# A change to a kernel

A Trainium2 kernel in raw Bass. Each change is traced through the code before it is run; then its result is given, and at the end why.

## The inputs

The reference program's inputs, by name, type and shape:

~~~text
L0_attn_a_x: float32 [16, 256, 128]
L0_attn_a_Wq: float32 [128, 128]
L0_attn_a_bq: float32 [128]
L0_attn_a_Wk: float32 [128, 128]
L0_attn_a_bk: float32 [128]
L0_attn_a_Wv: float32 [128, 128]
L0_attn_a_bv: float32 [128]
L0_attn_a_W1: float32 [128, 128]
L0_attn_a_b1: float32 [128]
L0_attn_a_W2: float32 [512, 128]
L0_attn_a_b2: float32 [512]
L0_attn_a_W3: float32 [128, 512]
L0_attn_a_b3: float32 [128]
L0_attn_b_Wq: float32 [128, 128]
L0_attn_b_bq: float32 [128]
L0_attn_b_Wk: float32 [2, 128, 128]
L0_attn_b_bk: float32 [2, 128]
L0_attn_b_Wv: float32 [2, 128, 128]
L0_attn_b_bv: float32 [2, 128]
L0_attn_b_Wo: float32 [128, 128]
L0_attn_b_bo: float32 [128]
L0_attn_b_ln_g: float32 [128]
L0_attn_b_ln_b: float32 [128]
L0_ffn_router_w: float32 [8, 128]
L0_ffn_w1: float32 [8, 512, 128]
L0_ffn_w2: float32 [8, 128, 512]
L1_attn_a_in_proj_w: float32 [512, 128]
L1_attn_a_conv_w: float32 [256, 1, 4]
L1_attn_a_x_proj_w: float32 [96, 256]
L1_attn_a_dt_proj_w: float32 [256, 64]
L1_attn_a_dt_proj_b: float32 [256]
L1_attn_a_A_log: float32 [256, 16]
L1_attn_a_D: float32 [256]
L1_attn_a_out_proj_w: float32 [128, 256]
L1_attn_b_W_qkv: float32 [128, 384]
L1_attn_b_W_proj: float32 [128, 128]
L1_attn_b_b_proj: float32 [128]
L1_attn_b_lambda_q1: float32 [4]
L1_attn_b_lambda_k1: float32 [4]
L1_attn_b_lambda_q2: float32 [4]
L1_attn_b_lambda_k2: float32 [4]
L1_attn_b_subln_w: float32 [8]
L1_ffn_Wg: float32 [128, 8]
L1_ffn_W1: float32 [8, 128, 256]
L1_ffn_W2: float32 [8, 256, 128]
L2_attn_a_W_in: float32 [512, 128]
L2_attn_a_W_x: float32 [34, 256]
L2_attn_a_W_dt: float32 [256, 1]
L2_attn_a_b_dt: float32 [256]
L2_attn_a_A_log: float32 [256, 16]
L2_attn_a_B_bias: float32 [16]
L2_attn_a_C_bias: float32 [16]
L2_attn_a_B_norm_w: float32 [16]
L2_attn_a_C_norm_w: float32 [16]
L2_attn_a_rope_freqs: float32 [8]
L2_attn_a_D: float32 [256]
L2_attn_a_W_out: float32 [128, 256]
L2_attn_b_W_Q: float32 [128, 1024]
L2_attn_b_W_K: float32 [128, 1024]
L2_attn_b_W_V: float32 [128, 1024]
L2_attn_b_gn_weight: float32 [128]
L2_attn_b_gn_bias: float32 [128]
L2_ffn_signatures_raw: float32 [64, 128]
L2_ffn_knot_values: float32 [8]
L2_ffn_temperature: float32 [1]
L2_ffn_compress_w1: float32 [128, 32]
L2_ffn_compress_b1: float32 [32]
L2_ffn_compress_w2: float32 [32, 2]
L2_ffn_compress_b2: float32 [2]
L2_ffn_spline_w1: float32 [64, 2, 16]
L2_ffn_spline_b1: float32 [64, 16]
L2_ffn_spline_w2: float32 [64, 16, 1]
L2_ffn_spline_b2: float32 [64, 1]
L2_ffn_directions: float32 [64, 128]
L2_ffn_norm_gamma: float32 [128]
L2_ffn_norm_beta: float32 [128]
L2_ffn_output_scale: float32 [1]
L3_attn_a_q_w: float32 [128, 128]
L3_attn_a_kv_w: float32 [16, 128]
L3_attn_a_proj_w: float32 [128, 128]
L3_attn_a_proj_b: float32 [128]
L3_attn_b_Wq: float32 [128, 128]
L3_attn_b_bq: float32 [128]
L3_attn_b_Wk: float32 [128, 128]
L3_attn_b_bk: float32 [128]
L3_attn_b_Wv: float32 [128, 128]
L3_attn_b_bv: float32 [128]
L3_attn_b_Wo: float32 [128, 128]
L3_attn_b_bo: float32 [128]
L3_attn_b_g1: float32 [128]
L3_attn_b_be1: float32 [128]
L3_attn_b_W1: float32 [128, 512]
L3_attn_b_b1: float32 [512]
L3_attn_b_W2: float32 [512, 128]
L3_attn_b_b2: float32 [128]
L3_attn_b_g2: float32 [128]
L3_attn_b_be2: float32 [128]
L3_ffn_router_w: float32 [8, 128]
L3_ffn_router_b: float32 [8]
L3_ffn_w1: float32 [8, 1024, 128]
L3_ffn_b1: float32 [8, 1024]
L3_ffn_w2: float32 [8, 128, 512]
L3_ffn_b2: float32 [8, 128]
~~~

## The kernel

This version passes the check below. Parts that the changes do not touch are left out, as marked.

~~~python
from contextlib import ExitStack
import numpy as np
import concourse.bass as bass
from concourse import mybir
F32 = mybir.dt.float32
BF16 = mybir.dt.bfloat16
U32 = mybir.dt.uint32
I32 = mybir.dt.int32
ALU = mybir.AluOpType
ACT = mybir.ActivationFunctionType
AX = mybir.AxisListType
P = 128
# ... lines 13 to 16 left out
GROUP = GT * P
GROUPS = TILES // GT
# ... lines 19 to 30 left out
    def sb(self, name, shape, dt=F32):
        return self.stack.enter_context(self.nc.sbuf_tensor(f"{self.name}_{name}", shape, dt))
# ... lines 33 to 60 left out
def load_all(nc, k, weights):
    NT, NC = 64, 8
    NS = NC + NT
    with Scope(nc, "load") as s:
# ... lines 65 to 84 left out
        def _(dve):
            nc.vector.memset(k.PICK[:], 0.0).then_inc(cleared, 1)
            nc.vector.memset(k.ones[:], 1.0)
# ... lines 88 to 255 left out
def keep_best_two(nc, dve, s, values, best, early, keep):
# ... lines 257 to 260 left out
    weight = early[:].rearrange("p (a e) -> p a e", a=1).to_broadcast([P, TILES, 8])
    def per_tile(buf):
        return buf[:].rearrange("p (t a) -> p t a", a=1).to_broadcast([P, TILES, 8])
# ... lines 264 to 280 left out
def softmax8(nc, k, name, top2_first, bias=None):
    with Scope(nc, name) as s:
# ... lines 283 to 290 left out
        def per_tile(ap):
            return ap.rearrange("p (t a) -> p t a", a=1).to_broadcast([P, TILES, 8])
        @block.vector
        def _(dve):
            if bias is not None:
                nc.vector.tensor_tensor(logits, logits, bias[:].rearrange("p (a e) -> p a e", a=1)
                                        .to_broadcast([P, TILES, 8]), ALU.add)
# ... lines 298 to 322 left out
def sparse_experts(nc, k, name, consts, choices, up_chunks, chunks, gated=False):
# ... lines 324 to 328 left out
    before, carry, carry8, steps, tile_no = (consts[f"c_{n}"] for n in ("before", "carry16", "carry8", "steps", "tile_no"))
    with Scope(nc, name) as s:
# ... lines 331 to 382 left out
        def _(dve):
# ... lines 384 to 390 left out
            counts = incl[:].rearrange("p h e t -> p (h e) t")[:, :, HT - 1:HT].to_broadcast([P, 16, HT])
            nc.vector.tensor_tensor(reach[:], counts, steps[:].rearrange("p (a n) -> p a n", a=1).to_broadcast([P, 16, HT]), ALU.is_gt)
# ... lines 393 to 404 left out
            nc.vector.tensor_tensor(by_expert, by_expert, base[:].rearrange("p (n a) -> p n a", a=1).to_broadcast([P, 16, HT]), ALU.add)
# ... lines 406 to 420 left out
            last_tile = ends[:].rearrange("p (h a e) -> p h a e", h=2, a=1)[:, :, :, 0:7].to_broadcast([P, 2, NH, 7])
            nc.vector.tensor_tensor(own[:], last_tile, tile_no[:, 0:NH].rearrange("p (h j e) -> p h j e", h=1, e=1).to_broadcast([P, 2, NH, 7]), ALU.is_le)
# ... lines 423 to 427 left out
            if choices == 2:
                for c, chosen in enumerate((low, high)):
                    nc.vector.tensor_tensor(hit[:], by_token, half_of(chosen[:]).rearrange("p h (t a) -> p h t a", a=1).to_broadcast([P, 2, HT, 8]), ALU.is_equal)
# ... lines 431 to 442 left out
            def shift(j):
# ... lines 444 to 446 left out
                for n, (to, came) in enumerate(((shifted_b, up_b), (shifted_a, up))):
                    bias = biases[:, bass.ds(first + (1 - n) * chunks, chunks)].rearrange("p (c a) -> p c a", a=1).to_broadcast([P, chunks, P])
# ... lines 449 to 517 left out
        def _(pool):
            if gated:
                nc.gpsimd.tensor_tensor(spread[:],
                                        k.bufs["L3_ffn_b2"][:].rearrange("p (a d) -> p a d", a=1).to_broadcast([P, HT, D]),
                                        k.bufs["c_own_tile"][:].rearrange("p (t a) -> p t a", a=1).to_broadcast([P, HT, D]),
# ... lines 523 to 560 left out
        def _(pe):
# ... lines 562 to 564 left out
            nc.tensor.matmul(ranks[1], k.ones[:], mask[:].rearrange("p h e t -> p (h e t)"), start=True, stop=True).then_inc(ranked, 1)
# ... lines 566 to 632 left out
def claim_by_capacity(nc, k, name):
    cap = TOKENS // 8
    BITS = 30
    with Scope(nc, name) as s:
        before, carry, weight = s.sb("before", [P, P]), s.sb("carry", [P, 8 * TILES]), s.sb("weight", [P, 8, TILES])
# ... lines 638 to 640 left out
        turned, same, lines = s.sb("turned", [P, 256]), s.sb("same", [P, P]), s.sb("lines", [8, P])
# ... lines 642 to 651 left out
        def over_tiles(ap):
            return ap.rearrange("p (e a) -> p e a", a=1).to_broadcast([P, 8, TILES])
        def over_experts(ap):
            return ap.rearrange("p (a t) -> p a t", a=1).to_broadcast([P, 8, TILES])
# ... lines 656 to 664 left out
        def _(dve):
# ... lines 666 to 673 left out
            for n in range(BITS // 2):
                nc.vector.tensor_tensor(cand[:], best[:].bitcast(U32).to_broadcast([P, 4]), bits[:, n, :], ALU.bitwise_or)
# ... lines 676 to 684 left out
            nc.vector.tensor_copy(lines[:], best[0:8, 0:1].to_broadcast([8, P])).then_inc(lined, 1)
# ... lines 686 to 732 left out
        def _(pe):
# ... lines 734 to 744 left out
            nc.tensor.matmul(total[:], k.ones[:], count[:], start=True, stop=True)
            nc.tensor.matmul(ties_before[:], before[:], ties, start=True, stop=True)
            nc.tensor.matmul(ties_tile[:], k.ones[:], ties, start=True, stop=True).then_inc(ranked, 1)
# ... lines 748 to 761 left out
def per_row(ap, n):
    return ap.rearrange("p (m a) -> p m a", a=1).to_broadcast([P, ap.shape[1], n])
def l0_attn_a(nc, k, name):
    PAIRS = BATCH // 2
    with Scope(nc, name) as s:
# ... lines 767 to 797 left out
        def _(pe):
# ... lines 799 to 815 left out
            def mix(u, m):
                since(pe, mixed, u - m)
                pe.wait_ge(exped, u + 1)
                for kt in range(TPB):
                    nc.tensor.matmul(den_ps[m], k.ones[:], e[m][:, kt, :], start=(kt == 0), stop=(kt == TPB - 1))
# ... lines 821 to 914 left out
        def _(dve):
            def add_bias(u, m):
                dve.wait_ge(projected, u + 1)
                nc.vector.tensor_tensor(qkv[m][:], proj[:, :, 0:3 * D],
                                        w["L0a_bqkv"][:].rearrange("p (a n) -> p a n", a=1).to_broadcast([P, TPB, 3 * D]), ALU.add).then_inc(biased, 1)
# ... lines 920 to 960 left out
def l0_attn_b(nc, k, name):
    QK = 3 * D
    HD = 8
    PAIRS = BATCH // 2
    with Scope(nc, name) as s:
# ... lines 966 to 976 left out
        on, ont = s.two("on", [P, TPB, D]), s.two("ont", [P, SEQ])
# ... lines 978 to 1096 left out
        def _(dve):
            def add_bias(u, m):
# ... lines 1099 to 1101 left out
                nc.vector.tensor_tensor(z[m][:, :, 4 * D:5 * D], proj_v[:, :, 0:D],
                                        w["L0b_b"][:, 4 * D:5 * D].rearrange("p (a d) -> p a d", a=1).to_broadcast([P, TPB, D]),
# ... lines 1104 to 1165 left out
def l3_attn_b(nc, k, name):
    HD, CH = 8, 4
    PAIRS = BATCH // 2
    with Scope(nc, name) as s:
# ... lines 1170 to 1181 left out
        rows, at, hid = s.two("rows", [P, TPB, D]), s.two("at", [P, SEQ]), s.two("hid", [P, CH, SEQ])
# ... lines 1183 to 1346 left out
        def _(dve):
            def over_tiles(ap):
                return ap.rearrange("p (a n) -> p a n", a=1).to_broadcast([P, TPB, ap.shape[1]])
# ... lines 1350 to 1417 left out
def l3_attn_a(nc, k, name):
    H, HD, WIN = 16, 8, 32
# ... lines 1420 to 1422 left out
    with Scope(nc, name) as s:
# ... lines 1424 to 1568 left out
        def _(dve):
# ... lines 1570 to 1590 left out
            def keep_v(u, m):
                dve.wait_ge(v_up, u + 1)
                blocks = w["c_blocks32x8"][:].rearrange("p (a n) -> p a n", a=1).to_broadcast([P, WPG, HB * HD])
# ... lines 1594 to 1613 left out
ED, CHH, NST = 256, 2, 16
class StateScan:
# ... lines 1616 to 1633 left out
    def pe_spread(self, pe, g, par, n):
        if n == 0:
            pe.wait_ge(self.split_ready, g + 1)
        self.nc.tensor.matmul(self.spread[:], self.pick[:, n:n + 1].to_broadcast([96, P]),
# ... lines 1638 to 1642 left out
    def sp_rows(self, sp, g, bc_ready):
# ... lines 1644 to 1649 left out
        for n in range(NST):
            if g > 0 or n >= 4:
                sp.wait_ge(self.hc_ready, g * (2 * NST) + 2 * (n - 3))
            sp.dma_start(self.c_rows[n % 4], self.c_kept[g % 2][n:n + 1, :].to_broadcast([P, GROUP])).then_inc(self.c_landed[n % 4], 16)
# ... lines 1654 to 1701 left out
    def dve_input(self, dve, g, par, n):
        dve.wait_ge(self.spread_ready, g * NST + (n + 1))
        b = self.spread[:].rearrange("p (a t) -> p a t", a=1).to_broadcast([P, CHH, GROUP])
# ... lines 1705 to 1721 left out
def l1_attn_a(nc, k, name):
    R, TAPS = 64, 4
    with Scope(nc, name) as s:
# ... lines 1725 to 1730 left out
        F = R + 2 * NST
# ... lines 1732 to 1738 left out
        aux = s.ps("aux", [P, 2, GROUP])
# ... lines 1740 to 1752 left out
        def _(pe):
            def project_in(q, j, ready):
                for i in range(CHH):
                    last = nc.tensor.matmul(aux[:, i, :], w["L1a_win"][:, (j + i) * P:(j + i + 1) * P],
# ... lines 1757 to 1764 left out
            def convolve(q, first, count):
                if first == 0:
                    pe.wait_ge(padded_ready, q + 1)
                for piece in range(first, first + count):
                    i, j = divmod(piece, TAPS)
                    last = nc.tensor.matmul(aux[:, i, :].rearrange("p (b t) -> p b t", b=BPG), taps[:, i, j, :], padded[:, i, :, j:j + SEQ],
# ... lines 1771 to 1773 left out
            def project_bc(q):
                pe.wait_ge(xc_ready, q + 1)
                for i in range(CHH):
                    last = nc.tensor.matmul(aux[0:F, 0, :], w["L1a_wx"][:, i * F:(i + 1) * F], flat_xc(q, i), start=(i == 0), stop=(i == 1))
                last.then_inc(bc_up, 1)
            def project_dt(q):
                pe.wait_ge(bc_ready, q + 1)
                since(pe, added, q - 1)
                for i in range(CHH):
                    last = nc.tensor.matmul(aux[:, i, :], w["L1a_wdt"][:, i * P:(i + 1) * P], dt[:], start=True, stop=True)
                last.then_inc(dt_up, 1)
            def project_out(q):
                pe.wait_ge(scan.y_ready, q + 1)
                for i in range(CHH):
                    for t in range(GT):
                        last = nc.tensor.matmul(aux[:, 1, t * P:(t + 1) * P], y[:, i, t * P:(t + 1) * P], w["L1a_wout"][:, i * D:(i + 1) * D],
# ... lines 1790 to 1864 left out
        def _(act):
            def pad(q):
                act.wait_ge(x_up, q + 1)
                since(act, conv_up, q)
                nc.scalar.copy(padded[:, :, :, TAPS - 1:], aux[:].rearrange("p i (b t) -> p i b t", b=BPG)).then_inc(padded_ready, 1)
            def keep_z(q):
                act.wait_ge(z_up, q + 1)
                since(act, scan.y_ready, q - 1)
                nc.scalar.copy(z[q % 2][:], aux[:]).then_inc(z_kept, 1)
            def gate_x(q):
# ... lines 1875 to 1877 left out
                nc.scalar.activation(xc[q % 2][:], aux[:].rearrange("p i (b t) -> p i b t", b=BPG), ACT.Silu).then_inc(xc_ready, 1)
# ... lines 1879 to 1881 left out
            def keep_bc(q):
                act.wait_ge(bc_up, q + 1)
                nc.scalar.copy(dt[:], aux[0:R, 0, :])
                since(act, scan.c_saved, 16 * q)
                nc.scalar.copy(scan.rest[0:2 * NST, :], aux[R:F, 0, :]).then_inc(bc_ready, 1)
            def sizes(q):
                act.wait_ge(dt_up, q + 1)
                since(act, delta_ready, q)
                for i in range(CHH):
                    nc.scalar.activation(soft[:, i, :], aux[:, i, :], ACT.Abs, bias=w["L1a_bdt"][:, i:i + 1])
            def positives(q):
                for i in range(CHH):
                    last = nc.scalar.activation(raw[:, i, :], aux[:, i, :], ACT.Relu, bias=w["L1a_bdt"][:, i:i + 1])
# ... lines 1895 to 1907 left out
            sizes(0)
# ... lines 1909 to 1913 left out
            for g in range(GROUPS):
                late = 2 if g == 0 else 0
                for n in range(NST):
                    if n == 0:
                        act.wait_ge(delta_ready, g + 1)
                    scan.act_state(act, g, g % 2, n, g == 0)
                    if n == (4 if g == 0 else 1):
                        if g + 1 < GROUPS:
                            gate_x(g + 1)
                        gate_z(g)
                    if g + 1 < GROUPS:
                        if n == (6 if g == 0 else 3):
                            keep_bc(g + 1)
                        if n == 6 + late:
                            sizes(g + 1)
                            positives(g + 1)
                        if n == 7 + late:
                            log_term(g + 1)
                        if n == 8 + late:
                            keep_z(g + 1)
                    if g + 2 < GROUPS:
                        if n == 10 + late:
                            pad(g + 2)
        @block.vector
        def _(dve):
            def make_delta(q):
                dve.wait_ge(soft_ready, q + 1)
                nc.vector.tensor_tensor(delta[q % 2][:], raw[:], soft[:], ALU.add).then_inc(delta_ready, 1)
                dve.drain()
                nc.vector.tensor_tensor(dx[q % 2][:], delta[q % 2][:], xc[q % 2][:].rearrange("p i b t -> p i (b t)"), ALU.mult)
                dve.drain()
            def gate_y(q):
                dve.wait_ge(scan.added_up, (q + 1) * NST)
                dve.wait_ge(z_ready, q + 1)
                nc.vector.tensor_tensor(y[:], scan.y_ps[:], z[q % 2][:], ALU.mult).then_inc(scan.y_ready, 1)
            def add_out(q):
                dve.wait_ge(out_ready, q + 1)
                x = k.X[:, q * GT:(q + 1) * GT, :]
                nc.vector.tensor_tensor(x, x, aux[:, 1, :].rearrange("p (t d) -> p t d", d=D), ALU.add).then_inc(added, 1)
            dve.wait_ge(a_exp, 1)
            nc.vector.tensor_scalar(a[:], a[:], -1.0, None, ALU.mult).then_inc(a_ready, 1)
            dve.wait_ge(loaded, 16 * len(names))
            dve.wait_ge(cleared, 1)
            for i in range(CHH):
                for j in range(TAPS):
                    nc.vector.tensor_scalar(taps[:, i, j, :], k.ident[:], w["L1a_conv"][:, i * TAPS + j:i * TAPS + j + 1], None, ALU.mult)
                last = nc.vector.tensor_scalar(direct[:, i, :], k.ident[:], w["L1a_d"][:, i:i + 1], None, ALU.mult)
            last.then_inc(diag_ready, 1)
            nc.vector.memset(scan.da[:, :, :, 0:1], 0.0)
            make_delta(0)
            for g in range(GROUPS):
                scan.dve_input(dve, g, g % 2, 0)
                for n in range(NST):
                    scan.dve_state(dve, g, g % 2, n, g == 0)
                    if g > 0:
                        if n == 1:
                            gate_y(g - 1)
                        if n == 4:
                            add_out(g - 1)
                        if n == 6:
                            take_stats(nc, dve, k, (g - 1) * GT, GT)
                    if g + 1 < GROUPS and n == (10 if g == 0 else 8):
                        make_delta(g + 1)
            gate_y(GROUPS - 1)
            add_out(GROUPS - 1)
            take_stats(nc, dve, k, (GROUPS - 1) * GT, GT)
def l2_attn_a(nc, k, name):
    RMS_EPS, A_FLOOR = float(np.finfo(np.float32).eps), 1e-4
    HALF_TURN, TURN = float(np.pi), 2 * float(np.pi)
    TURN_HI = 6.28125
    TURN_LO = TURN - TURN_HI
    ROUND = 1.5 * 2.0 ** 23
    BC, DT, LAM = 2 * NST, 32, 64
    F = LAM + 1
    with Scope(nc, name) as s:
        names = [("L2a_win", [P, 4 * P]), ("L2a_wx", [P, CHH * F]), ("L2a_bdt", [P, CHH]), ("L2a_alog", [P, CHH * NST]),
                 ("L2a_d", [P, CHH]), ("L2a_wout", [P, CHH * D]), ("L2a_bias", [F, 1]), ("L2a_norm", [BC, 1]), ("L2a_freq", [2 * BC, 1]),
                 ("c_phase", [2 * BC, 1]), ("c_mean16", [BC, P]), ("c_quarter_turn", [BC, BC]), ("c_not_first", [2 * BC, GROUP]),
                 ("c_pick", [96, 2 * NST])]
        w = {n: s.sb(n, shape) for n, shape in names}
        wdt = s.sb("wdt", [DT + 1, ED])
        loaded = s.sem("loaded")
        layer_norm(nc, k, name + "_ln", loads=[(w[n][:], k.dram[n], loaded) for n, _ in names] + \
# ... lines 1997 to 2007 stand in the diff
        cum, ang, turns = s.sb("cum", [2 * BC, GROUP]), s.sb("ang", [2 * BC, GROUP]), s.sb("turns", [2 * BC, GROUP])
        sine, cosine = s.sb("sine", [BC, GROUP]), s.sb("cosine", [BC, GROUP])
        raw = s.sb("raw", [P, CHH, GROUP])
        cb = vt[0:NST, :]
        ahead = s.sb("ahead", [P, CHH, BPG, SEQ])
        y = s.sb("y", [P, CHH, GROUP])
        aux = s.ps("aux", [P, 2, GROUP])
        scan = StateScan(nc, k, s, delta, dx, a)
        bc = scan.rest[0:BC, :]
        consts_exp, consts_ready, cleared, diag_ready = (s.sem(n) for n in ("consts_exp", "consts_ready", "cleared", "diag_ready"))
        x_up, xp_ready, z_up, z_kept, z_ready = (s.sem(n) for n in ("x_up", "xp_ready", "z_up", "z_kept", "z_ready"))
        ssm_up, ssm_ready, dt_up, dt_read, soft_ready = (s.sem(n) for n in ("ssm_up", "ssm_ready", "dt_up", "dt_read", "soft_ready"))
        mean_up, root_ready, v_ready, turned, vt_ready = (s.sem(n) for n in ("mean_up", "root_ready", "v_ready", "turned", "vt_ready"))
        delta_ready, sum_up, cum_ready, ang_ready, sin_ready = (s.sem(n) for n in ("delta_ready", "sum_up", "cum_ready", "ang_ready", "sin_ready"))
        lam_ready, lam_up, lam_read, dx_ready, pick_ready = (s.sem(n) for n in ("lam_ready", "lam_up", "lam_read", "dx_ready", "pick_ready"))
        bc_ready, c_up, cb_ready, cb_up, corrected = (s.sem(n) for n in ("bc_ready", "c_up", "cb_ready", "cb_up", "corrected"))
        out_ready, added = s.sem("out_ready"), s.sem("added")
        block = s.block()
        n_loads = len(names) + 1
        def since(engine, sem, count):
            if count > 0:
                engine.wait_ge(sem, count)
        @block.tensor
        def _(pe):
            def project_in(q, j, ready):
                for i in range(CHH):
                    last = nc.tensor.matmul(aux[:, i, :], w["L2a_win"][:, (j + i) * P:(j + i + 1) * P],
                                            k.XNT[:, q * GROUP:(q + 1) * GROUP], start=True, stop=True)
                last.then_inc(ready, 1)
            def project_x(q):
                since(pe, cum_ready, q)
                since(pe, vt_ready, q)
                project_in(q, 0, x_up)
            def project_ssm(q):
                pe.wait_ge(xp_ready, q + 1)
                for i in range(CHH):
                    last = nc.tensor.matmul(aux[0:F, 1, :], w["L2a_wx"][:, i * F:(i + 1) * F], xp[q % 2][:, i, :], start=(i == 0), stop=(i == 1))
                last.then_inc(ssm_up, 1)
            def project_z(q):
                pe.wait_ge(lam_read, q + 1)
                pe.wait_ge(ssm_ready, min(q + 2, GROUPS))
                project_in(q, 2, z_up)
            def project_dt(q):
                since(pe, z_kept, q)
                pe.wait_ge(ssm_ready, q + 1)
                for i in range(CHH):
                    last = nc.tensor.matmul(aux[:, i, :], wdt[DT:DT + 1, i * P:(i + 1) * P], ssm[DT:DT + 1, :], start=True, stop=True)
                last.then_inc(dt_up, 1)
            def spread_mean(q):
                pe.wait_ge(dt_read, q + 1)
                nc.tensor.matmul(aux[:, 1, :], w["c_mean16"][:], vsq, start=True, stop=True).then_inc(mean_up, 1)
            def sum_delta(q):
                pe.wait_ge(delta_ready, q + 1)
                since(pe, corrected, q)
                for i in range(CHH):
                    last = nc.tensor.matmul(aux[0:2 * BC, 0, :], k.ones[:, 0:2 * BC], delta[q % 2][:, i, :], start=(i == 0), stop=(i == 1))
                last.then_inc(sum_up, 1)
            def turn_v(q):
                pe.wait_ge(v_ready, q + 1)
                since(pe, added, q - 1)
                nc.tensor.matmul(aux[0:BC, 1, :], w["c_quarter_turn"][:], v[:], start=True, stop=True).then_inc(turned, 1)
# ... lines 2069 to 2076 stand in the diff
                if q + 1 < GROUPS:
                    pe.wait_ge(dt_read, q + 2)
                nc.tensor.matmul(aux[0:P - NST, 0, :], k.ident[0:BC, NST:P], bc, start=True, stop=True).then_inc(c_up, 1)
            def sum_cb(q):
                pe.wait_ge(cb_ready, q + 1)
                nc.tensor.matmul(aux[:, 0, :], k.ones[0:NST, :], cb, start=True, stop=True).then_inc(cb_up, 1)
            def take_correction(q):
                pe.wait_ge(corrected, q + 1)
                for i in range(CHH):
                    nc.tensor.matmul(scan.y_ps[:, i, :], minus[:], size[:, i, :], start=False, stop=False)
            def add_direct(q):
                for i in range(CHH):
                    nc.tensor.matmul(scan.y_ps[:, i, :], direct[:, i, :], xp[q % 2][:, i, :], start=False, stop=False)
            def project_out(q):
                pe.wait_ge(scan.y_ready, q + 1)
                pe.wait_ge(root_ready, min(q + 3, GROUPS))
                for i in range(CHH):
                    for t in range(GT):
                        last = nc.tensor.matmul(aux[:, 1, t * P:(t + 1) * P], y[:, i, t * P:(t + 1) * P], w["L2a_wout"][:, i * D:(i + 1) * D],
                                                start=(i == 0 and t == 0), stop=(i == 1), skip_group_check=True)
                last.then_inc(out_ready, 1)
            def between(g, n):
                q, r = g + 1, g + 2
                if n == 0:
                    sum_cb(g)
                if n == 1 and g > 0:
                    project_out(g - 1)
                if n == 4:
                    take_correction(g)
                if n == 6:
                    add_direct(g)
                if q < GROUPS:
                    if n == 2:
                        sum_delta(q)
                    if n == 3:
                        turn_v(q)
                    if n == 5 and r < GROUPS:
                        project_x(r)
                    if n == 8:
                        spread_lam(q)
                    if n == 9 and r < GROUPS:
# ... lines 2118 to 2126 stand in the diff
            pe.wait_ge(loaded, 16 * n_loads)
            project_x(0)
            project_ssm(0)
            project_dt(0)
            spread_mean(0)
            sum_delta(0)
            turn_v(0)
            project_x(1)
            pe.wait_ge(diag_ready, 1)
            spread_lam(0)
            project_ssm(1)
            project_z(0)
            project_dt(1)
            pe.wait_ge(pick_ready, 1)
            scan.pe_spread(pe, 0, 0, 0)
            spread_mean(1)
            move_c(0)
            scan.pe_rows_free(pe, 0, 0)
            scan.pe_spread(pe, 0, 0, 1)
            for g in range(GROUPS):
                for n in range(NST):
                    scan.pe_state(pe, g, g % 2, n, g == 0, g + 1 == GROUPS, lambda: between(g, n))
            project_out(GROUPS - 1)
        @block.sync
        def _(sp):
            for g in range(GROUPS):
                scan.sp_rows(sp, g, bc_ready)
# ... lines 2154 to 2159 stand in the diff
            for g in range(GROUPS):
                for n in range(NST):
                    scan.pool_state(pool, g, n, g == 0)
        @block.scalar
        def _(act):
            def log_table():
                nc.scalar.preload_act_table_set("natural_log_exp_and_others")
            def gate_x(q):
                act.wait_ge(x_up, q + 1)
                since(act, scan.added_up, (q - 2) * NST + 7)
                since(act, dx_ready, q - 1)
                nc.scalar.activation(xp[q % 2][:], aux[:], ACT.Silu).then_inc(xp_ready, 1)
            def gate_z(q):
                nc.scalar.activation(z[q % 2][:], z[q % 2][:], ACT.Silu).then_inc(z_ready, 1)
            def sines(q):
                nc.scalar.preload_act_table_set("silu_and_others")
                act.wait_ge(ang_ready, q + 1)
                since(act, bc_ready, q)
                nc.scalar.activation(sine[:], ang[0:BC, :], ACT.Sin)
                nc.scalar.activation(cosine[:], ang[BC:2 * BC, :], ACT.Sin).then_inc(sin_ready, 1)
                since(act, lam_up, q)
                nc.scalar.activation(lam[LAM:F, :], ssm[LAM:F, :], ACT.Tanh, scale=0.5).then_inc(lam_ready, 1)
            def keep_ssm(q):
                act.wait_ge(ssm_up, q + 1)
                nc.scalar.activation(vsq, aux[0:BC, 1, :], ACT.Square, bias=w["L2a_bias"][0:BC, :])
                nc.scalar.activation(ssm[:], aux[0:F, 1, :], ACT.Identity, bias=w["L2a_bias"][:]).then_inc(ssm_ready, 1)
            def keep_z(q):
                act.wait_ge(z_up, q + 1)
                since(act, scan.y_ready, q - 1)
                nc.scalar.copy(z[q % 2][:], aux[:]).then_inc(z_kept, 1)
            def sizes(q):
                act.wait_ge(dt_up, q + 1)
                since(act, dx_ready, q)
                since(act, delta_ready, q)
                for i in range(CHH):
                    nc.scalar.activation(size[:, i, :], aux[:, i, :], ACT.Abs, bias=w["L2a_bdt"][:, i:i + 1])
                for i in range(CHH):
                    last = nc.scalar.activation(raw[:, i, :], aux[:, i, :], ACT.Relu, bias=w["L2a_bdt"][:, i:i + 1])
                last.then_inc(dt_read, 1)
                act.drain()
            def log_term(q):
                nc.scalar.activation(size, size, ACT.Exp, scale=-1.0)
                act.drain()
                nc.scalar.activation(size, size, ACT.Ln, bias=1.0).then_inc(soft_ready, 1)
            def root(q):
                act.wait_ge(mean_up, q + 1)
                since(act, v_ready, q)
                nc.scalar.activation(rinv[:], aux[0:BC, 1, :], ACT.Ln, bias=RMS_EPS)
                act.drain()
                nc.scalar.activation(rinv[:], rinv[:], ACT.Exp, scale=-0.5).then_inc(root_ready, 1)
            def keep_vt(q):
                act.wait_ge(turned, q + 1)
                since(act, cb_up, q)
                nc.scalar.copy(vt[:], aux[0:BC, 1, :]).then_inc(vt_ready, 1)
            act.wait_ge(loaded, 16 * n_loads)
            log_table()
            nc.scalar.activation(a[:], w["L2a_alog"][:], ACT.Exp)
            act.wait_ge(cleared, 2)
            nc.scalar.activation(fsoft[:], fsoft[:], ACT.Exp)
            act.drain()
            nc.scalar.activation(fsoft[:], fsoft[:], ACT.Ln, bias=1.0).then_inc(consts_exp, 1)
            gate_x(0)
            log_table()
            keep_ssm(0)
            sizes(0)
            root(0)
            log_term(0)
            keep_vt(0)
            sines(0)
            gate_x(1)
            log_table()
            keep_ssm(1)
            keep_z(0)
            sizes(1)
            log_term(1)
            act.wait_ge(consts_ready, 1)
            act.wait_ge(delta_ready, 1)
            for g in range(GROUPS):
                q, r = g + 1, g + 2
                for n in range(NST):
                    scan.act_state(act, g, g % 2, n, g == 0)
                    if n == 6 and q < GROUPS:
                        sines(q)
                        log_table()
                    if n == 8:
                        nc.scalar.preload_act_table_set("silu_and_others")
                        if r < GROUPS:
                            gate_x(r)
                        gate_z(g)
                        log_table()
                    if q < GROUPS:
                        if n == 0:
# ... lines 2252 to 2265 stand in the diff
            def make_delta(q):
                dve.wait_ge(soft_ready, q + 1)
                nc.vector.tensor_tensor(delta[q % 2][:], raw[:], size, ALU.add).then_inc(delta_ready, 1)
            def normalise_v(q):
                dve.wait_ge(root_ready, q + 1)
                nc.vector.scalar_tensor_tensor(out=v[:], in0=ssm[0:BC, :], scalar=w["L2a_norm"][:], in1=rinv[:], op0=ALU.mult, op1=ALU.mult).then_inc(v_ready, 1)
            def sum_up_delta(q):
                dve.wait_ge(sum_up, q + 1)
                nc.vector.tensor_tensor_scan(cum[:], w["c_not_first"][:], aux[0:2 * BC, 0, :], 0.0, ALU.mult, ALU.add).then_inc(cum_ready, 1)
            def angles(q):
                since(dve, sin_ready, q)
                dve.drain()
                nc.vector.tensor_scalar(ang[:], cum[:], freq[:], w["c_phase"][:], ALU.mult, ALU.add)
                dve.drain()
                nc.vector.tensor_scalar(turns[:], ang[:], 1.0 / TURN, ROUND, ALU.mult, ALU.add)
                dve.drain()
                nc.vector.tensor_scalar(turns[:], turns[:], -ROUND, None, ALU.add)
                dve.drain()
                nc.vector.scalar_tensor_tensor(out=ang[:], in0=turns[:], scalar=-TURN_HI, in1=ang[:], op0=ALU.mult, op1=ALU.add)
                dve.drain()
                nc.vector.scalar_tensor_tensor(out=ang[:], in0=turns[:], scalar=-TURN_LO, in1=ang[:], op0=ALU.mult, op1=ALU.add)
                dve.drain()
                nc.vector.tensor_scalar(ang[:], ang[:], 3.1415925, -3.1415925, ALU.min, ALU.max).then_inc(ang_ready, 1)
            def turn_bc(q):
                dve.wait_ge(vt_ready, q + 1)
                dve.wait_ge(sin_ready, q + 1)
                nc.vector.tensor_tensor(vt[:], vt[:], sine[:], ALU.mult)
                nc.vector.tensor_tensor(v[:], v[:], cosine[:], ALU.mult)
                dve.drain()
                since(dve, scan.c_saved, 16 * q)
                nc.vector.tensor_tensor(bc, v[:], vt[:], ALU.add).then_inc(bc_ready, 1)
                scan.dve_split(dve, q % 2)
            def split_delta(q):
                dve.wait_ge(lam_up, q + 1)
                dve.drain()
                nc.vector.tensor_tensor(raw[:], delta[q % 2][:], aux[:, 0:1, :].to_broadcast([P, CHH, GROUP]), ALU.mult).then_inc(lam_read, 1)
                dve.drain()
                by_seq = [b[:].rearrange("p i (b t) -> p (i b) t", b=BPG) for b in (delta[q % 2], raw)]
                nc.vector.tensor_tensor(ahead[:].rearrange("p i b t -> p (i b) t")[:, :, 0:SEQ - 1],
                                        by_seq[0][:, :, 1:SEQ], by_seq[1][:, :, 1:SEQ], ALU.subtract)
                nc.vector.tensor_copy(by_seq[1][:, :, 0:1], by_seq[0][:, :, 0:1])
                dve.drain()
            def make_dx(q):
                ahead_x = ahead[:].rearrange("p i b t -> p i (b t)")
                nc.vector.tensor_tensor(dx[q % 2][:], raw[:], ahead_x, ALU.add)
                dve.drain()
                nc.vector.tensor_tensor(dx[q % 2][:], dx[q % 2][:], xp[q % 2][:], ALU.mult)
                nc.vector.tensor_tensor(soft, ahead_x, xp[q % 2][:], ALU.mult).then_inc(dx_ready, 1)
                dve.drain()
            def multiply_cb(q):
                dve.wait_ge(c_up, q + 1)
                nc.vector.tensor_tensor(cb, scan.rest[0:NST, :], aux[0:NST, 0, :], ALU.mult).then_inc(cb_ready, 1)
            def correct(q):
                dve.wait_ge(cb_up, q + 1)
                nc.vector.tensor_tensor(size, soft, aux[:, 0:1, :].to_broadcast([P, CHH, GROUP]), ALU.mult).then_inc(corrected, 1)
            def gate_y(q):
                dve.wait_ge(scan.added_up, (q + 1) * NST)
                dve.wait_ge(z_ready, q + 1)
                nc.vector.tensor_tensor(y[:], scan.y_ps[:], z[q % 2][:], ALU.mult).then_inc(scan.y_ready, 1)
            def add_out(q):
                dve.wait_ge(out_ready, q + 1)
                x = k.X[:, q * GT:(q + 1) * GT, :]
                nc.vector.tensor_tensor(x, x, aux[:, 1, :].rearrange("p (t d) -> p t d", d=D), ALU.add).then_inc(added, 1)
            dve.wait_ge(loaded, 16 * n_loads)
            nc.vector.scalar_tensor_tensor(out=fsoft[:], in0=w["L2a_freq"][:], scalar=-1.0, in1=w["L2a_freq"][:],
                                           op0=ALU.mult, op1=ALU.min).then_inc(cleared, 1)
            for i in range(CHH):
                nc.vector.tensor_scalar(direct[:, i, :], k.ident[:], w["L2a_d"][:, i:i + 1], None, ALU.mult)
            nc.vector.tensor_scalar(minus[:], k.ident[:], -1.0, None, ALU.mult).then_inc(diag_ready, 1)
            dve.wait_ge(consts_exp, 1)
            nc.vector.tensor_scalar(a[:], a[:], -1.0, -A_FLOOR, ALU.mult, ALU.min)
            nc.vector.scalar_tensor_tensor(out=freq[:], in0=w["L2a_freq"][:], scalar=0.0, in1=fsoft[:], op0=ALU.max, op1=ALU.add)
            dve.drain()
            nc.vector.tensor_scalar(freq[:], freq[:], 1.0 / ED, None, ALU.mult).then_inc(consts_ready, 1)
            dve.drain()
            nc.vector.memset(scan.da[:, :, :, 0:1], 0.0)
            dve.wait_ge(cleared, 2)
            normalise_v(0)
            make_delta(0)
            sum_up_delta(0)
# ... lines 2346 to 2384 left out
def l2_attn_b(nc, k, name):
# ... lines 2386 to 2392 left out
    with Scope(nc, name) as s:
# ... lines 2394 to 2537 left out
        def _(dve):
            def twice(ap):
                return ap.rearrange("p (a n) -> p a n", a=1).to_broadcast([ap.shape[0], 2, ap.shape[1]])
            def over_tiles(ap):
                return ap[:].rearrange("p (a n) -> p a n", a=1).to_broadcast([P, GT, D])
# ... lines 2543 to 2620 left out
def l2_ffn(nc, k, name):
# ... lines 2622 to 2624 left out
    with Scope(nc, name + "_pick") as s:
# ... lines 2626 to 2628 left out
        at = s.sb("at", [P, TILES * NS])
# ... lines 2630 to 2650 left out
        def _(dve):
# ... lines 2652 to 2670 left out
            def first_largest(vals, n, first, out):
                def spread(ap):
                    return ap.rearrange("p (t a) -> p t a", a=1).to_broadcast([P, TILES, n])
# ... lines 2674 to 2677 left out
                nc.vector.tensor_tensor(out, out, first[:].rearrange("p (a n) -> p a n", a=1).to_broadcast([P, TILES, n]), ALU.mult)
# ... lines 2679 to 2685 left out
            def over_cluster(ap):
                return ap.rearrange("p t (c a) -> p (t c) a", a=1).to_broadcast([P, TILES * NC, 8])
            gq = gates[:, :, NC:NS].rearrange("p t (c n) -> p t c n", n=8)
            qq = q[:].rearrange("p t (c n) -> p t c n", n=8)
            own4 = own[:].rearrange("p t (c a) -> p t c a", a=1).to_broadcast([P, TILES, NC, 8])
# ... lines 2691 to 2700 left out
    with Scope(nc, name + "_mix") as s:
# ... lines 2702 to 2704 left out
        RING = 4
        picked, pt, hid = ([s.sb(f"{n}{i}", shape) for i in range(RING)] for n, shape in
                                 (("picked", [P, TPB * NT]), ("pt", [P, P]), ("hid", [CH, SEQ])))
# ... lines 2708 to 2727 left out
        def _(pe):
            pe.wait_ge(loaded, 16 * len(names))
            pe.wait_ge(table_ready, 1)
            with pe.Fori(0, BATCH // RING) as turn:
                for pair in ((0, 1), (2, 3)):
                    for m in pair:
                        u = turn * RING + m
                        pe.wait_ge(picked_ready, u + 1)
                        nc.tensor.transpose(pt_ps[m][:, 0:P], picked[m][:], k.ident[:])
# ... lines 2737 to 2752 left out
        def _(act):
            act.wait_ge(loaded, 16 * len(names))
            act.sem_inc(rows_used, 2)
            with act.Fori(0, BATCH // RING) as turn:
                for pair in ((0, 1), (2, 3)):
                    act.wait_ge(rows_used, turn * 2 + (pair[0] // 2 + 1))
                    for m in pair:
                        u = turn * RING + m
                        nc.scalar.copy(picked[m][:].rearrange("p (t n) -> p t n", n=NT), k.PICK[:, bass.ds(u * TPB, TPB), :]).then_inc(picked_ready, 1)
# ... lines 2762 to 2788 left out
        def _(dve):
            def over_tiles(ap):
                return ap[:].rearrange("p (a n) -> p a n", a=1).to_broadcast([P, PT, D])
            def mix(turn, half):
# ... lines 2793 to 2797 left out
                nc.vector.tensor_tensor(a[:], weights, comp2[half][:].rearrange("p t (j g) -> p t j g", g=1).to_broadcast([P, PT, 2, G2]), ALU.mult)
# ... lines 2799 to 2844 left out
def l1_attn_b(nc, k, name):
    H, HD, VD, VC = 16, 4, 8, 32
    UNITS, RING, ROWS, NG = 2 * BATCH, 4, 36, 4
# ... lines 2848 to 2852 left out
    with Scope(nc, name) as s:
# ... lines 2854 to 2858 left out
        lam, sub, prod = s.sb("lam", [P, 2]), s.sb("sub", [P, D]), s.sb("prod", [P, 2, HD])
# ... lines 2860 to 3094 left out
        def _(act):
            act.wait_ge(consts_ready, 1)
            nc.scalar.activation(lam[:], lam[:], ACT.Exp).then_inc(exped, 1)
# ... lines 3098 to 3154 left out
        def _(pool):
# ... lines 3156 to 3163 left out
            def split_tops(turn, n):
                pool.wait_ge(t_neg_ready, turn * RING + (n + 1))
                halves = lambda buf: buf.rearrange("h (t q) -> h t q", t=TPB)
                once = k.ones[0:H, :].rearrange("h (t q) -> h t q", t=1).to_broadcast([H, TPB, P])
# ... lines 3168 to 3174 left out
            def subtract_maps(b, par):
# ... lines 3176 to 3180 left out
                nc.gpsimd.tensor_scalar(att[:, 1, :, :], att[:, 1, :, :], lam[:, 0:1], None, ALU.mult)
# ... lines 3182 to 3185 left out
            def norm_heads(b):
# ... lines 3187 to 3192 left out
                nc.gpsimd.tensor_tensor(by_tile, by_tile, sub[:].rearrange("p (a n) -> p a n", a=1).to_broadcast([P, TPB, D]), ALU.mult).then_inc(o_ready, 1)
# ... lines 3194 to 3214 left out
        def _(dve):
# ... lines 3216 to 3225 left out
            nc.vector.tensor_scalar(sub[:].rearrange("p (h d) -> p h d", h=H),
                                    w["L1b_sub"][:].rearrange("p (a d) -> p a d", a=1).to_broadcast([P, H, VD]),
# ... lines 3228 to 3231 left out
            nc.vector.tensor_reduce(lam[:], prod[:], AX.X, ALU.add).then_inc(consts_ready, 1)
            dve.wait_ge(exped, 1)
            nc.vector.tensor_tensor(lam[:, 0:1], lam[:, 1:2], lam[:, 0:1], ALU.subtract)
            dve.drain()
            nc.vector.tensor_scalar(lam[:, 0:1], lam[:, 0:1], -LAMBDA_INIT, None, ALU.add).then_inc(consts_ready, 1)
# ... lines 3237 to 3280 left out
def layouts(inp):
# ... lines 3282 to 3296 left out
    o["c_before"] = np.triu(np.ones((P, P), np.float32), 1)
# ... lines 3298 to 3326 left out
    o["c_blocks32x8"] = np.kron(np.eye(4, dtype=np.float32), np.ones((32, 8), np.float32))
# ... lines 3328 to 3337 left out
    both = lambda n: np.concatenate([a[f"L2_attn_a_{c}_{n}"][even_odd] for c in "BC"]).reshape(32, 1)
# ... lines 3339 to 3344 left out
    o["c_mean16"] = np.tile(np.kron(np.eye(2, dtype=np.float32), np.ones((16, 16), np.float32) / 16), (1, 4))
# ... lines 3346 to 3371 left out
    o["c_same_expert"] = np.kron(np.ones((16, 16), np.float32), np.eye(8, dtype=np.float32))
# ... lines 3373 to 3378 left out
    o["c_heads8"] = np.kron(np.eye(16, dtype=np.float32), np.ones((8, 8), np.float32))
# ... lines 3380 to 3403 left out
def build(nc, dram, out, plan):
    k = Core(nc, dram)
    with k.stack:
# ... lines 3407 to 3412 left out
        k.ones = k.keep("ones", [P, P])
# ... lines 3414 to 3457 left out
~~~

## The check

Each version is built for the chip and then run in the instruction-level simulator with its race detector on. The run must end, and the outputs must be finite and agree with the reference within bounds. A version can fail by a data race, a semaphore race, a deadlock, NaN or inf, wrong values, a read of memory that it has not written, or a refusal by the build. The simulator fills memory that was never written with NaN and refuses most reads of bytes that still belong to an earlier tile.

## Change 1, to the kernel above

~~~diff
--- before.py
+++ after.py
@@ -1997,11 +1997,11 @@
             [(wdt[DT:DT + 1, :], k.dram["L2a_wdt"], loaded)])
         a, freq, fsoft = s.sb("a", [P, CHH * NST]), s.sb("freq", [2 * BC, 1]), s.sb("fsoft", [2 * BC, 1])
         direct, minus = s.sb("direct", [P, CHH, P]), s.sb("minus", [P, P])
-        half_row = s.sb("half_row", [F, P])
+        half_row = s.sb("half_row", [F + 1, P])
         ssm = s.sb("ssm", [F, GROUP])
         picked, logits = flat(k.PICK[:]), flat(k.LOG[:])
         size = picked[:, 0:CHH * GROUP].rearrange("p (i t) -> p i t", i=CHH)
-        vsq, lam = picked[0:BC, CHH * GROUP:(CHH + 1) * GROUP], picked[0:F, CHH * GROUP:(CHH + 1) * GROUP]
+        vsq, lam = picked[0:BC, CHH * GROUP:(CHH + 1) * GROUP], picked[0:F + 1, CHH * GROUP:(CHH + 1) * GROUP]
         soft = logits[:, 2 * GROUP:(2 + CHH) * GROUP].rearrange("p (i t) -> p i t", i=CHH)
         xp, z, delta, dx = [[s.sb(f"{n}{i}", [P, CHH, GROUP]) for i in range(2)] for n in ("xp", "z", "delta", "dx")]
         v, rinv, vt = (s.sb(n, [BC, GROUP]) for n in ("v", "rinv", "vt"))
@@ -2069,8 +2069,7 @@
             def spread_lam(q):
                 pe.wait_ge(xp_ready, min(q + 2, GROUPS))
                 pe.wait_ge(lam_ready, q + 1)
-                nc.tensor.matmul(aux[:, 0, :], half_row[LAM:LAM + 1, :], k.ones[LAM:LAM + 1, 0:1].to_broadcast([1, GROUP]), start=True, stop=False)
-                nc.tensor.matmul(aux[:, 0, :], half_row[LAM:LAM + 1, :], lam[LAM:LAM + 1, :], start=False, stop=True).then_inc(lam_up, 1)
+                nc.tensor.matmul(aux[:, 0, :], half_row[LAM:LAM + 2, :], lam[LAM:LAM + 2, :], start=True, stop=True).then_inc(lam_up, 1)
             def move_c(q):
                 pe.wait_ge(bc_ready, q + 1)
                 pe.wait_ge(z_kept, q + 1)
@@ -2118,9 +2117,9 @@
                         project_ssm(r)
                     if n == 10:
                         project_z(q)
-                    if n == 12 and r < GROUPS:
+                    if n == 11 and r < GROUPS:
                         project_dt(r)
-                    if n == 14:
+                    if n == 13:
                         if r < GROUPS:
                             spread_mean(r)
                         move_c(q)
@@ -2154,6 +2153,7 @@
         @block.gpsimd
         def _(pool):
             nc.gpsimd.memset(ahead[:, :, :, SEQ - 1:SEQ], 0.0)
+            nc.gpsimd.memset(lam[LAM:LAM + 2, :], 1.0)
             nc.gpsimd.memset(half_row[:], 0.5).then_inc(cleared, 1)
             pool.wait_ge(loaded, 16 * n_loads)
             nc.gpsimd.tensor_copy(scan.pick[:], w["c_pick"][:]).then_inc(pick_ready, 1)
@@ -2252,14 +2252,14 @@
                             root(q)
                         if n == 5:
                             keep_vt(q)
-                        if n == 12:
+                        if n == 11:
                             keep_z(q)
                     if r < GROUPS:
-                        if n == 11:
+                        if n == 10:
                             keep_ssm(r)
+                        if n == 12:
+                            sizes(r)
                         if n == 14:
-                            sizes(r)
-                        if n == 15:
                             log_term(r)
         @block.vector
         def _(dve):
~~~

### Trace

1. The diff, hunk by hunk.
- Hunk 1: `half_row` grows from `[F, P]` = [65, 128] to [66, 128]. The view `lam` of `k.PICK` grows from partitions 0:65 to 0:66, with the same columns `CHH*GROUP:(CHH+1)*GROUP` as `vsq`.
- Hunk 2: `spread_lam` replaces two K=1 matmuls with one K=2 matmul on partitions 64:66 into `aux[:, 0, :]`. `lam_up` stays on the last matmul.
- Hunk 3 (PE): `project_dt(r)` moves from n=12 to 11. `spread_mean(r)` and `move_c(q)` move from 14 to 13.
- Hunk 4 (Pool): new `memset(lam[LAM:LAM + 2, :], 1.0)`, placed before the `half_row` memset that increments `cleared`.
- Hunk 5 (ACT): `keep_z(q)` 12 to 11, `keep_ssm(r)` 11 to 10, `sizes(r)` 14 to 12, `log_term(r)` 15 to 14.

2. Shapes and space. LAM = 64 and F = 65, so `lam[LAM:F]` is partition 64 only. `half_row` keeps 128 x 4 = 512 bytes per partition, so SBUF use does not grow. Both matmul operands are fp32 in SBUF and start at partition 64, a legal row position, with K=2. The output is one half of `aux`, as before. The memset is a GpSimd write to SBUF starting at partition 64.

3. Value. The old result was 0.5·1 + 0.5·tanh. The new result is 0.5·lam[64] + 0.5·lam[65]. It agrees if partition 65 holds 1.0 at every read and partition 64 holds the Tanh. `half_row[:]` is set to 0.5 on all 66 partitions.

4. Does anything overwrite partition 65 of those columns? `vsq` covers partitions 0:32. `size` covers columns 0:CHH*GROUP, which are disjoint. The Tanh writes partition 64 only. No printed line in this scope touches partition 65, so one memset serves groups 0 to GROUPS-1.

5. Is the memset ordered before the Tanh on partition 64? The ACT prologue runs `act.wait_ge(cleared, 2)` before `sines(0)`. `cleared` has two incrementers, the DVE `fsoft` op and the Pool `half_row` memset, so the value 2 needs both. The increment sits on the instruction after the new memset, not on the new memset itself.

6. Does that increment cover the earlier memset? The Trainium skill, "GPSIMD Engine Reference", states that core k owns partitions 16k to 16k+15. It states that each core starts the next instruction when its own share of the previous one is finished, and that an instruction completes only when all eight cores are done. It warns that consecutive Pool instructions are no barrier between different cores. Partitions 64 and 65 belong to core 4. Core 4 also writes partitions 64 and 65 of `half_row` in the next instruction, so completion of that instruction follows core 4's share of the `lam` memset. The cross-core warning concerns a Pool read of another core's write, and no such read occurs here. The chain is: memset, `cleared` = 2, ACT Tanh, `lam_ready` = 1, then `pe.wait_ge(lam_ready, q + 1)` in `spread_lam(0)`. It orders the write-after-write on partition 64 and the PE read of partition 65.

7. Earlier users of those `k.PICK` bytes. `layer_norm` and the scope entry are left out, so their ordering against this Pool write cannot be traced. The neighbours on Pool are writes to `ahead` and `half_row`, which are other tensors. The removed matmul carried no wait and no increment.

8. PSUM flags. The single matmul has `start=True, stop=True` on `aux[:, 0, :]`, the region the removed first matmul already opened with `start=True`. No group is left open in that half at n=8, because `sum_delta` ends with `stop=(i == 1)` at n=2.

9. Program order within each engine.
- PE before: n=8 `spread_lam`, 9 `project_ssm`, 10 `project_z`, 12 `project_dt`, 14 `spread_mean` then `move_c`. After: 8, 9, 10, 11, 13. The sequence is unchanged.
- ACT before: 11 `keep_ssm`, 12 `keep_z`, 14 `sizes`, 15 `log_term`. After: 10, 11, 12, 14. This sequence is also unchanged.
- Only the interleaving with `act_state` and `pe_state` moves, so the printed waits need rechecking for data and for cycles.

10. Data waits, g=1 (q=2, r=3).
- `keep_ssm(3)` waits `ssm_up` >= 4, from `project_ssm(3)`. It overwrites `ssm`, read by `normalise_v(2)`, `project_dt(2)` and the Tanh of `sines(2)`. `project_ssm(3)` follows `turn_v(2)` (`v_ready` >= 3) and `spread_lam(2)` (`lam_ready` >= 3) on PE, so those readers are done.
- `keep_z(2)` waits `z_up` >= 3 and `y_ready` >= 1.
- `project_dt(3)` waits `z_kept` >= 3 and `ssm_ready` >= 4 before it overwrites both halves of `aux`.
- `sizes(3)` waits `dt_up` >= 4, `dx_ready` >= 3 and `delta_ready` >= 3.
- `spread_mean(3)` waits `dt_read` >= 4. `move_c(2)` waits `bc_ready` >= 3, `z_kept` >= 3 and `dt_read` >= 4.

11. Does `sizes(r)` overwrite `size` while `take_correction(g)` still reads it? That matmul pair is issued at PE n=4, and `project_dt(r)` at n=11 gives `dt_up`. The Trainium skill, "PSUM — Partial Sum Buffer", states that matmuls start and complete in program order, so `dt_up` covers the read. `log_term(r)` follows the `act.drain()` that ends `sizes`.

12. Cycles between PE and ACT. The distances, as PE step to ACT step:
- `project_ssm` 9 to `keep_ssm` 10 (was 11).
- `project_z` 10, which needs `ssm_ready` from `keep_ssm`, now at ACT step 10.
- `keep_z` at ACT 11 to `project_dt` at PE 11 (was 12 to 12).
- `project_dt` 11 to `sizes` 12 (was 12 to 14).
- `sizes` 12 to `spread_mean` 13 (was 14 to 14).

Each ACT producer stays at the same or an earlier step than its PE consumer. ACT waits after `act_state(n)` for PE work of step n-1. That pattern already runs at `gate_x`-style distances of one or more steps only if PE step n-1 needs no state beyond n. The prologue issues `pe_spread` for states 0 and 1 before the loop, a lead of two. The bodies of `pe_state` and `act_state` are left out, so the exact lead is not printed. In the printed lines no wait points at later work.

13. A correction to step 12: the `gate_x` distance is 5 to 8, so it does not test a distance of one. The printed argument is that PE at step n-1 consumes state n-1, which ACT has already issued before it blocks at step n.

14. DVE. `sizes(r)` at 12 needs `dx_ready` >= r from `make_dx(q)`. `move_c(q)` at 13 needs `turn_bc(q)`. The DVE loop is left out. `project_z(q)` at PE 10 already needs `lam_read` from `split_delta(q)`, and `make_dx` consumes the output of that function. `sines(q)` at ACT 6 feeds `turn_bc(q)`. The exact step of `make_dx` is not printed.

15. First and last trips. At g=0, `keep_z(1)` has `since(..., 0)` and skips that wait, and `sizes(2)` needs `dx_ready` >= 2. At g = GROUPS-2, r is out of range, so only `keep_z(q)` and `move_c(q)` run, and the `dt_read` wait is skipped by `if q + 1 < GROUPS`. At g = GROUPS-1 none of the moved calls runs. The counts are unchanged on every trip.

16. Weighing. No fault is certain. The possible ones, in order of being met, are a race report on the new memset, whose increment sits one instruction later, and a deadlock from the tighter schedule against the unprinted DVE loop. The riskiest new access is the PE read of `lam[64:66]` after the Pool memset. It is closed by `act.wait_ge(cleared, 2)` followed by `pe.wait_ge(lam_ready, q + 1)`. The forecast is a pass.

Verdict before the run: it passes the check (chance of passing: 66 in 100).

### Result

The version failed with a data race.

~~~text
RaceCondition: Serialization hazard (Pool instruction with Q7 core 4 writing SBUF partitions 64-79 then Pool instruction with Q7 core 0 writing SBUF partitions 64-79): the earlier instruction is Pool instruction #1002 and engine Pool is only synchronized with Pool instructions through #1001 when the current instruction issues; two Q7 cores both reading, or both writing, the same 16 SBUF partitions at the same time can corrupt data and hang the Pool engine (seen on trn2 hardware). Make the Pool engine wait for the earlier instruction's completion before it issues the current one.
Earlier instruction:
I-33768 :  PL Memset out=[dt.float32@s8_l2_attn_a_ahead_set+255:[[1024, 128], [256, 4]]] mode=Const constant=0 
Current instruction:
I-33769 :  PL Memset out=[dt.float32@PICK_set+132096:[[2048, 2], [1, 512]]] mode=Const constant=1065353216 
~~~

## Trying a fix

The message pairs Pool instruction #1002, the `ahead` memset of 128 partitions, with the new `lam[LAM:LAM + 2, :]` memset. A Pool instruction's cores are counted from its operand's start partition. `ahead` starts at 0, so core 4 writes partitions 64-79; `lam[LAM:LAM + 2, :]` starts at 64, so core 0 writes there. Pool is synchronized only through #1001, so both cores may be writing those partitions together. Step 6 gave the new memset to core 4. The same slip recurs one line later: `half_row[:]` starts at 0, so core 4 reaches its partitions 64 and 65 while core 0 may still be writing `lam`. A repair must remove both overlaps and complete the ones before the Tanh and the PE read. Writing them on the Vector engine, ahead of the `fsoft` increment, does that without two Pool waits.

~~~diff
--- before.py
+++ after.py
@@ -2154,5 +2154,4 @@
         def _(pool):
             nc.gpsimd.memset(ahead[:, :, :, SEQ - 1:SEQ], 0.0)
-            nc.gpsimd.memset(lam[LAM:LAM + 2, :], 1.0)
             nc.gpsimd.memset(half_row[:], 0.5).then_inc(cleared, 1)
             pool.wait_ge(loaded, 16 * n_loads)
@@ -2328,4 +2327,5 @@
                 nc.vector.tensor_tensor(x, x, aux[:, 1, :].rearrange("p (t d) -> p t d", d=D), ALU.add).then_inc(added, 1)
             dve.wait_ge(loaded, 16 * n_loads)
+            nc.vector.memset(lam[LAM:LAM + 2, :], 1.0)
             nc.vector.scalar_tensor_tensor(out=fsoft[:], in0=w["L2a_freq"][:], scalar=-1.0, in1=w["L2a_freq"][:],
                                            op0=ALU.mult, op1=ALU.min).then_inc(cleared, 1)
~~~

Both remaining Pool memsets start at partition 0, as in the passing kernel. The ones precede the Vector increment of `cleared`, so `act.wait_ge(cleared, 2)` and then `lam_ready` order them before the Tanh and the PE read. No count or space total changes. The first fault may have hidden a deadlock or race in the moved steps, since the Vector loop and `pe_state` are left out; the printed waits show none, so a pass is likely. Chance of passing: 77 in 100.

The patched version passed the check.

The run confirms that moving the ones to the Vector engine passes; it was not run on a chip. The patch cures the fault: no Pool memset in that printed block starts off partition 0. The overlap with `half_row` was not tested alone. The order of the new Vector write after earlier uses of those `k.PICK` bytes rests on left-out lines and on the passing run. Given up is the early write on Pool, since the memset now follows `dve.wait_ge(loaded, 16 * n_loads)`. The two-row matmul and the moved steps stay.

## Why change 1 failed

The deciding rule comes from the message: two Q7 cores both reading, or both writing, the same 16 partitions at the same time are a hazard, even in different tensors. The core that serves a partition is counted from the operand's start partition.

In the passing kernel the `ahead` memset was followed by `half_row[:]`, and both start at partition 0, so the same core served each block.

The message says that such a pair can corrupt data and hang the Pool engine, as seen on trn2 hardware.

The trace in hindsight. Step 6 went wrong: "Partitions 64 and 65 belong to core 4." It assumed a fixed partition-to-core map for an operand that starts at partition 64. With that, its argument from core 4 falls, but its conclusion that `cleared` covers the new memset stands: core 0 writes `lam` before its own share of `half_row`, and that instruction completes only when all eight cores are done.

Step 7 visited the reported pair and dismissed it: "The neighbours on Pool are writes to `ahead` and `half_row`, which are other tensors." It tested only for shared bytes. Step 6 also closed on "no such read occurs here". That is true, and the skill's warning is indeed about reads, but it does not clear two cores that both write.

Step 16 suspected the right instruction, but for its late increment and the PE read, not for the preceding memset. The deadlock it named did not appear: the patched version keeps the same moved steps and passed. The counts in steps 2, 9 and 10 hold.

To carry over. When a change adds a GpSimd instruction whose operand starts at a different partition from its Pool neighbours, see whether different cores reach the same 16 partitions in the two. If they do, check that Pool waits for the earlier one's completion before it issues the later one. Different tensors do not clear the pair: the check objects to two Q7 cores both reading, or both writing, the same 16 partitions.
